# A change to a kernel

A Trainium2 kernel in Tile. Each change is traced through the code before it is run; then its result is given, and at the end why.

## The inputs

The reference program's inputs, by name, type and shape:

~~~text
x: float32 [128, 64, 128]
ctx_1024: float32 [128, 64, 128]
mask_1xS2_if1: int32 [1, 64]
L0_xattn_ln1_g: float32 [128]
L0_xattn_ln1_b: float32 [128]
L0_xattn_w_qkv: float32 [384, 128]
L0_xattn_w_prj1: float32 [128, 128]
L0_xattn_b_prj1: float32 [128]
L0_xattn_ln2_g: float32 [128]
L0_xattn_ln2_b: float32 [128]
L0_xattn_w_q: float32 [128, 128]
L0_xattn_w_kv: float32 [256, 128]
L0_xattn_w_prj2: float32 [128, 128]
L0_xattn_b_prj2: float32 [128]
L0_xattn_ln3_g: float32 [128]
L0_xattn_ln3_b: float32 [128]
L0_xattn_w_fc1: float32 [512, 128]
L0_xattn_b_fc1: float32 [512]
L0_xattn_w_fc2: float32 [128, 512]
L0_xattn_b_fc2: float32 [128]
L1_xattn_norm_w: float32 [128]
L1_xattn_Wq: float32 [128, 128]
L1_xattn_Wkv: float32 [256, 128]
L1_xattn_Wo: float32 [128, 128]
L2_xattn_Wqkv: float32 [128, 384]
L2_xattn_Wo1: float32 [128, 128]
L2_xattn_bo1: float32 [128]
L2_xattn_g1: float32 [128]
L2_xattn_b1: float32 [128]
L2_xattn_Wq: float32 [128, 128]
L2_xattn_Wk: float32 [128, 128]
L2_xattn_Wv: float32 [128, 128]
L2_xattn_Wo2: float32 [128, 128]
L2_xattn_bo2: float32 [128]
L2_xattn_g2: float32 [128]
L2_xattn_b2: float32 [128]
L2_xattn_W1: float32 [128, 512]
L2_xattn_bf1: float32 [512]
L2_xattn_W2: float32 [512, 128]
L2_xattn_bf2: float32 [128]
L2_xattn_g3: float32 [128]
L2_xattn_b3: float32 [128]
L3_xattn_Wqkv: float32 [128, 384]
L3_xattn_bqkv: float32 [384]
L3_xattn_Wos: float32 [128, 128]
L3_xattn_bos: float32 [128]
L3_xattn_Wq: float32 [128, 128]
L3_xattn_bq: float32 [128]
L3_xattn_Wkv: float32 [128, 256]
L3_xattn_bkv: float32 [256]
L3_xattn_Woc: float32 [128, 128]
L3_xattn_boc: float32 [128]
L3_xattn_W1: float32 [128, 512]
L3_xattn_b1: float32 [512]
L3_xattn_W2: float32 [512, 128]
L3_xattn_b2: float32 [128]
~~~

## The kernel

This version passes the check below.

~~~python
import collections
import types
from contextlib import ExitStack
import numpy as np
import concourse.bass as bass
import concourse.tile as tile
from concourse import mybir
from concourse._compat import with_exitstack
from concourse.masks import make_identity
F32 = mybir.dt.float32
F32R = mybir.dt.float32r
BF16 = mybir.dt.bfloat16
I32 = mybir.dt.int32
AF = mybir.ActivationFunctionType
ALU = mybir.AluOpType
AX = mybir.AxisListType
PSUM = bass.MemoryType.PSUM
P = 128
SEQ = 64
HEADS = 16
HD = 8
NT = 4
GT = NT * P
GB = GT // SEQ
NU = 2
SG = GB // NU
TU = SG * SEQ
NP = HEADS // 2
NPAIR = GB // 2
NC = NP // 2
HID = 512
NC4 = HID // P
SCALE = HD ** -0.5
BIG = 2.0 ** 100
NQ = 4
NK = HEADS // NQ
QUART = P // NK
R_PAD, R_MAX = 0, 49
R_STEP = 11
R_LAST = (3 * NK - 1) * R_STEP
R_RUN = 6
MQ = 16
MK = 32
LAG = 3
W_COLS = {
    0: dict(wq1=P, wk1=P, wv1=P, wo1=P, wq2=P, wk2=P, wv2=P, wo2=P, fc2=HID),
    1: dict(wq=P, wqr=P, wk=P, wkr=P, wv=P, wo=P),
}
W_COLS[2] = W_COLS[3] = W_COLS[0]
W_WIDTH = 4 * P + HID
W_PUT = {0: ("wq1", "wk1", "wq2", "wk2"), 1: ("wq", "wqr", "wk", "wkr")}
W_PUT[2] = W_PUT[3] = W_PUT[0]
W_KEPT = {n: [name for name in W_COLS[n] if name not in W_PUT[n]] for n in W_COLS}
COLS = ["L0_ln1_g", "L0_ln1_b", "L0_ln2_g", "L0_ln2_b", "L0_ln3_g", "L0_ln3_b", "L1_norm_w",
        "L2_g1", "L2_b1", "L2_g2", "L2_b2", "L3_bq1", "L3_bk1", "L3_bq2", "L3_bk2",
        "L3_bv1", "L3_bv2",
        *[f"L{n}_bf1_{c}" for n in (0, 2, 3) for c in range(NC4)]]
B_PUT = ("L3_bq1", "L3_bk1", "L3_bq2", "L3_bk2")
ROWS = ["L0_bo1", "L0_bo2", "L0_bf2", "L2_bo1", "L2_g1", "L2_b1", "L2_bo2", "L2_g2", "L2_b2", "L2_bf2",
        "L2_g3", "L2_b3", "L3_bo1", "L3_bo2", "L3_bf2"]
K_COS, K_SIN, K_CAUSAL, K_WIDTH = 0, 64, 128, 192
VO = 32
VW = 16
BUFS = dict(
    m=4, s=1, w=1, st=3, mv=3, rstd=3, xn=3, hT=3, ctx=3, t=2, mx=2, d=2, mt=2, ms=2, e=4, a=2, sums=2, inv=1, z=3, oT=2,
    mask_t=1, mask_q=1, mask_k=1, qk=4,
    qx=3, kx=2, v=2, mr=3,
)
LAID_OUT = ("qx", "kx", "v", "mr")
IN_TURN = [kind for kind in BUFS if kind != "m"]
class Buf:
    def __init__(self, kind=None):
        self.kind, self.writers, self.readers, self.users, self.t = kind, [], [], set(), None
class Part:
    def __init__(self, engine, us, run, block, form):
        self.engine, self.us, self.run, self.block, self.form = engine, us, run, block, form
        self.before, self.after = set(), []
class Plan:
    AFTER = dict(PE=0.3, DVE=0.15, ACT=0.15, POOL=0.15, SP=0.1)
    SWITCH, SAME, HURRY, HOLD_UP, DMA_LAG, KB_US, PERIOD, SAVED = 0.15, 3.0, 12.0, 0.4, 2.4, 350.0, 10.0, 3.0
    def __init__(self):
        self.parts, self.block, self.short = [], 0, []
    def add(self, engine, us, run, reads=(), writes=(), fresh=(), form=None, kb=0, hurry=False, lag=0.0):
        p = Part(engine, us, run, self.block, form)
        p.fresh, p.kb, p.hurry, p.lag = tuple(fresh), kb, hurry, lag
        for b in reads:
            p.before.update(b.writers)
        for b in writes:
            p.before.update(b.writers, b.readers)
        for b in reads:
            b.readers.append(p)
        for b in writes:
            if b.readers:
                b.writers, b.readers = [], []
            b.writers.append(p)
        for b in (*reads, *writes):
            if b.kind:
                b.users.add(p)
        p.before.discard(p)
        for q in p.before:
            q.after.append(p)
        self.parts.append(p)
        return p
    def end_of(self, block):
        return block * self.PERIOD - self.SAVED * sum(block > n for n in self.short)
    def length(self, p):
        return p.us + p.lag + (self.DMA_LAG + p.kb / self.KB_US if p.engine == "SP" else 0.0)
    def order(self):
        for p in reversed(self.parts):
            p.due = min([self.end_of(p.block), *(q.due - self.AFTER[p.engine] for q in p.after)]) - self.length(p)
        for n, p in enumerate(self.parts):
            p.key = p.due - (self.HURRY if p.hurry else 0.0), n
            p.waits, p.ready, p.held = len(p.before), 0.0, []
        free = {kind: [0.0] * n for kind, n in BUFS.items()}
        turn = {}
        for p in self.parts:
            p.need = collections.Counter(b.kind for b in p.fresh)
            p.turn = {}
            for kind in p.need:
                if kind in IN_TURN:
                    p.turn[kind] = turn.setdefault(kind, 0)
                    turn[kind] += 1
            for b in p.fresh:
                b.left, b.until = len(b.users), 0.0
                for q in b.users:
                    q.held.append(b)
        turn = dict.fromkeys(turn, 0)
        queues = {}
        for p in self.parts:
            if not p.waits:
                queues.setdefault(p.engine, []).append(p)
        engine_at, form_of, dma_at, now, out = {}, {}, 0.0, 0.0, []
        def begin_at(p):
            at = p.ready
            for kind, n in p.need.items():
                if p.turn.get(kind, turn.get(kind)) != turn.get(kind) or len(free[kind]) < n:
                    return None
                at = max(at, *free[kind][:n])
            return at
        while len(out) < len(self.parts):
            started, later = False, []
            for engine in list(queues):
                queue = queues[engine]
                if engine_at.get(engine, 0.0) > now + 1e-9:
                    later.append(engine_at[engine])
                    continue
                able, soon = [], []
                for p in queue:
                    at = begin_at(p)
                    if at is None:
                        continue
                    us = p.us + (self.SWITCH if p.form and p.form != form_of.get(engine) else 0.0)
                    key = p.key[0] - (self.SAME if p.form and p.form == form_of.get(engine) else 0.0), p.key[1]
                    if at <= now + 1e-9:
                        able.append((key, p, us))
                    else:
                        soon.append((at, key))
                        later.append(at)
                able.sort(key=lambda a: a[0])
                for key, p, us in able:
                    if any(k < key and at < now + us - self.HOLD_UP for at, k in soon):
                        continue
                    break
                else:
                    continue
                queue.remove(p)
                for kind in p.need:
                    if kind in turn:
                        turn[kind] += 1
                for b in p.fresh:
                    free[b.kind].pop(0)
                form_of[engine] = p.form or form_of.get(engine)
                p.at, p.us_ = now, us
                end = engine_at[engine] = now + us
                if engine == "SP":
                    dma_at = max(dma_at, end) + p.kb / self.KB_US
                    end = dma_at + self.DMA_LAG + p.lag
                for b in p.held:
                    b.left -= 1
                    b.until = max(b.until, end + self.AFTER[engine])
                    if not b.left:
                        free[b.kind].append(b.until)
                for q in p.after:
                    q.waits -= 1
                    q.ready = max(q.ready, end + (self.AFTER[engine] + (engine != "SP") * p.lag
                                                  if q.engine != engine or engine == "SP" else 0.0))
                    if not q.waits:
                        queues.setdefault(q.engine, []).append(q)
                out.append(p)
                started = True
            if not started:
                assert later, "the plan is stuck"
                now = min(later)
        self.span = now
        return out
@with_exitstack
def kernel_body(ctx, tc, x, ctxT, mask, w0, w1, w2, w3, f0, f2, f3, cols, rows, consts, factors, out):
    nc = tc.nc
    ng = x.shape[0] // GT
    cp = ctx.enter_context(tc.tile_pool(name="const", bufs=1))
    pools = {}
    for kind, n in BUFS.items():
        if kind in LAID_OUT:
            continue
        space = {"space": PSUM} if kind in ("m", "s", "w") else {}
        pools[kind] = ctx.enter_context(tc.tile_pool(name=f"p_{kind}", bufs=n, **space))
    def make(b, shape, dtype, name):
        b.t = pools[b.kind].tile(shape, dtype, tag=b.kind, name=name)
        return b.t
    x_dram = x.rearrange("(g t p) d -> g p t d", t=NT, p=P)
    out_dram = out.rearrange("(g t p) d -> g p t d", t=NT, p=P)
    xs = [cp.tile([P, NT, P], F32, tag=f"x{g}", name=f"x{g}") for g in range(ng)]
    col_sb = cp.tile([P, len(COLS)], F32, tag="cols", name="col_sb")
    col_put = cp.tile([P, len(B_PUT)], F32, tag="col_put", name="col_put")
    row_sb = cp.tile([P, len(ROWS) * P], F32, tag="rows", name="row_sb")
    const_sb = cp.tile([P, K_WIDTH], F32, tag="consts", name="const_sb")
    mask_i = cp.tile([P, SEQ], I32, tag="mask_i", name="mask_i")
    ws = [cp.tile([P, W_WIDTH], F32, tag=f"w{i}", name=f"w{i}") for i in range(2)]
    w_put = [cp.tile([P, 4, P], F32, tag=f"wp{i}", name=f"wp{i}") for i in range(2)]
    f_high, f_low = (cp.tile([P, HID], F32R, tag=f"f_{t}", name=f"f_{t}") for t in ("high", "low"))
    ident = cp.tile([P, P], F32, tag="ident", name="ident")
    ident_b = cp.tile([P, P], BF16, tag="ident_b", name="ident_b")
    nhalf = cp.tile([P, NT], F32, tag="nhalf", name="nhalf")
    wide = cp.tile([P, BUFS["kx"] + BUFS["qx"], NQ, GT], F32, tag="wide", name="wide")
    vbds = [cp.tile([P, NPAIR, HEADS, VO], F32, tag=f"v{i}", name=f"v{i}") for i in range(BUFS["v"])]
    minus = cp.tile([P, SEQ], BF16, tag="minus", name="minus")
    minus_row = cp.tile([P, 1], F32, tag="minus_row", name="minus_row")
    mrs = [cp.tile([P, NQ, TU], BF16, tag=f"mr{i}", name=f"mr{i}") for i in range(BUFS["mr"])]
    pad = cp.tile([P, SEQ], F32, tag="pad", name="pad")
    pick_q = cp.tile([SEQ, SEQ // MQ, P], BF16, tag="pick_q", name="pick_q")
    pick_k = cp.tile([SEQ, SEQ // MK, NK, MK], BF16, tag="pick_k", name="pick_k")
    self_sees = cp.tile([P, SEQ], F32, tag="self_sees", name="self_sees")
    plan = Plan()
    add = plan.add
    X = [Buf() for _ in range(ng)]
    W, WP = [Buf(), Buf()], [Buf(), Buf()]
    F, COL, COLP, CONST, MASKI, IDENT, IDENTB, PADS, MRS = (Buf() for _ in range(9))
    ROW = {name: Buf() for name in ROWS}
    MASKS = {"causal": Buf(), "self": Buf(), "cross": Buf()}
    PICKS = Buf()
    def wt(n, name):
        start = W_KEPT[n].index(name) * P
        return ws[n % 2][:, start:start + W_COLS[n][name]]
    def wp(n, name):
        return w_put[n % 2][:, W_PUT[n].index(name)]
    def load_weights(n, put):
        w = (w0, w1, w2, w3)[n]
        width, at = w.shape[1], 0
        for name, cols_in in W_COLS[n].items():
            if name.startswith("wo"):
                for h in range(2):
                    nc.sync.dma_start(
                        wt(n, name)[h * SEQ:(h + 1) * SEQ],
                        bass.AP(
                            tensor=w.tensor, offset=w.offset + at + h * P,
                            ap=[[VW * width, HEADS // 2], [width, HD], [1, P]],
                        ),
                    )
                at += 2 * P
            else:
                to = put.t[:, W_PUT[n].index(name)] if name in W_PUT[n] else wt(n, name)
                nc.sync.dma_start(to, w[:, at:at + cols_in])
                at += cols_in
    def put_weights(n, name, put):
        w = put.t[:, W_PUT[n].index(name)].rearrange("p (k h d) -> p k d h", k=NK, d=HD)
        to = wp(n, name).rearrange("p (k d h) -> p k d h", k=NK, d=HD)
        if name.startswith("wq"):
            nc.vector.tensor_scalar(to, w, SCALE, None, ALU.mult)
        else:
            nc.vector.tensor_copy(to, w)
    def plan_weights(n):
        put = Buf("xn")
        def load():
            make(put, [P, 4, P], F32, "put")
            load_weights(n, put)
        add("SP", 6.0, load, writes=[W[n % 2], put], fresh=[put], kb=700)
        for name in W_PUT[n]:
            add("DVE", 0.35, lambda name=name: put_weights(n, name, put), [put], [WP[n % 2]])
    def put_rows(to, of, width, per_head=True):
        step = of.ap[0][0]
        for k in range(NK):
            nc.sync.dma_start(to[k * QUART:(k + 1) * QUART], bass.AP(
                tensor=of.tensor, offset=of.offset + (k * QUART * step if per_head else 0),
                ap=[[step, HD], [HD * step if per_head else 0, NQ], [1, width]],
            ))
    def plan_mlp_weights(n):
        fc = Buf("xn")
        def load():
            nc.sync.dma_start(make(fc, [P, HID], F32, "fc"), {0: f0, 2: f2, 3: f3}[n])
        def terms():
            nc.vector.tensor_copy(f_high, fc.t)
            nc.vector.tensor_tensor(f_low, fc.t, f_high.bitcast(F32), ALU.subtract)
        add("SP", 0.45, load, writes=[fc], fresh=[fc], kb=256)
        add("DVE", 1.2, terms, [fc], [F])
    def col(name):
        i = COLS.index(name)
        return col_sb[:, i:i + 1]
    def row(name):
        i = ROWS.index(name)
        return row_sb[:, i * P:(i + 1) * P].unsqueeze(1).to_broadcast([P, NT, P])
    causal = const_sb[:, K_CAUSAL:K_CAUSAL + SEQ]
    by_seq = lambda m: m.unsqueeze(1).to_broadcast([P, GB, SEQ])
    rope_cos, rope_sin = (by_seq(const_sb[:, k:k + SEQ]) for k in (K_COS, K_SIN))
    masks = {
        name: (cp.tile([P, SEQ // MK, SEQ], BF16, tag=f"{name}_k", name=f"{name}_k"),
               cp.tile([P, SEQ // MQ, SEQ], BF16, tag=f"{name}_q", name=f"{name}_q"))
        for name in MASKS
    }
    def lay_out_picks():
        nc.vector.memset(pick_q, 0.0)
        row = pick_q.ap[0][0]
        for j in range(3):
            n = min(R_RUN, MQ - R_RUN * j)
            for b in range(SEQ // MQ):
                to = bass.AP(tensor=pick_q.tensor, offset=pick_q.offset + b * P + j * R_STEP + 1,
                             ap=[[row, SEQ], [3 * R_STEP, NK], [1, n]])
                at = MQ * b + R_RUN * j
                nc.vector.tensor_copy(to, ident[0:SEQ, at:at + n].unsqueeze(1).to_broadcast([SEQ, NK, n]))
        for b in range(SEQ // MK):
            nc.vector.tensor_copy(
                pick_k[:, b], ident[0:SEQ, MK * b:MK * (b + 1)].unsqueeze(1).to_broadcast([SEQ, NK, MK]))
    def plan_picks():
        pm = Buf("m")
        def turn():
            make(pm, [P, SEQ], F32, "pm")
            for b in range(SEQ // MQ):
                nc.tensor.matmul(pm.t, pick_q[:, b], ident_b[0:SEQ, 0:SEQ], start=b == 0, stop=b == SEQ // MQ - 1)
        def lay_out():
            for m in mrs:
                nc.vector.tensor_copy(
                    m.rearrange("p n (b q) -> p (n b) q", q=SEQ), pm.t.unsqueeze(1).to_broadcast([P, NQ * SG, SEQ]))
        add("DVE", 3.0, lay_out_picks, [IDENT], [PICKS])
        add("PE", 0.5, turn, [PICKS, IDENTB], [pm], [pm], "full")
        add("DVE", 2.6, lay_out, [pm], [MRS])
    def plan_mask(name, sees, reads):
        mt_, pm, pb, by_query, by_key = Buf("mask_t"), Buf("m"), Buf("m"), Buf("mask_q"), Buf("mask_k")
        def lay_out():
            m = make(mt_, [P, 2, SEQ], F32, "mask_t")
            nc.vector.tensor_scalar(m, sees.unsqueeze(1).to_broadcast([P, 2, SEQ]), 1.0, BIG, ALU.subtract, ALU.mult)
            nc.vector.tensor_copy(make(by_query, [P, SEQ], BF16, "mask_q"), m[:, 0, :])
        def turn():
            make(by_key, [P, SEQ], BF16, "mask_k")
            nc.tensor.transpose(make(pm, [P, P], F32, "pm"), mt_.t.rearrange("p e k -> p (e k)"), ident)
        def put():
            make(pb, [P, SEQ // MK + SEQ // MQ, SEQ], F32, "pb")
            for b in range(SEQ // MK):
                nc.tensor.matmul(pb.t[:, b], pick_k[:, b].rearrange("p k r -> p (k r)"), by_key.t[0:SEQ], start=True, stop=True)
            for b in range(SEQ // MQ):
                nc.tensor.matmul(pb.t[:, SEQ // MK + b], pick_q[:, b], by_query.t[0:SEQ], start=True, stop=True)
        def keep():
            nc.vector.tensor_copy(masks[name][0], pb.t[:, 0:SEQ // MK])
            nc.vector.tensor_scalar(masks[name][1], pb.t[:, SEQ // MK:], minus_row, None, ALU.subtract)
        add("DVE", 0.5, lay_out, reads, [mt_, by_query], [mt_, by_query])
        add("PE", 0.3, turn, [mt_, IDENT], [pm], [pm, by_key], "full")
        add("DVE", 0.3, lambda: nc.vector.tensor_copy(by_key.t, pm.t[:, 0:SEQ]), [pm], [by_key])
        add("PE", 0.6, put, [by_query, by_key, PICKS], [pb], [pb], "full")
        add("DVE", 0.8, keep, [pb, IDENT], [MASKS[name]])
    def lay_out_pads():
        nc.vector.tensor_copy(pad, mask_i)
        nc.vector.tensor_mul(self_sees, causal, pad)
    def plan_normalized(g, eps, rms=False):
        xg = xs[g]
        st, mv, rstd, xn = Buf("st"), Buf("mv"), Buf("rstd"), Buf("xn")
        def stats(ts):
            if ts[0] == 0:
                make(st, [P, NT, 6], F32, "st")
            for t in ts:
                nc.vector.bn_stats(st.t[:, t, :], xg[:, t, :])
        def gathered():
            make(mv, [P, NT, 2], F32, "mv")
            for t in range(NT):
                nc.vector.bn_aggr(mv.t[:, t, :], st.t[:, t, :])
        def spread():
            r = make(rstd, [P, NT], F32, "rstd")
            if rms:
                nc.gpsimd.tensor_tensor(r, mv.t[:, :, 0], mv.t[:, :, 0], ALU.mult)
                nc.gpsimd.tensor_tensor(r, r, mv.t[:, :, 1], ALU.add)
                nc.gpsimd.tensor_scalar(r, r, eps, None, ALU.add)
            else:
                nc.gpsimd.tensor_scalar(r, mv.t[:, :, 1], eps, None, ALU.add)
            nc.gpsimd.tensor_tensor(r, r, nhalf, ALU.pow)
        def scaled(ts):
            if ts[0] == 0:
                make(xn, [P, NT, P], F32, "xn")
            for t in ts:
                r = rstd.t[:, t:t + 1]
                if rms:
                    nc.vector.tensor_scalar(xn.t[:, t, :], xg[:, t, :], r, None, ALU.mult)
                else:
                    nc.vector.tensor_scalar(xn.t[:, t, :], xg[:, t, :], mv.t[:, t, 0:1], r, ALU.subtract, ALU.mult)
        for ts in ((0, 1), (2, 3)):
            add("DVE", 0.57, lambda ts=ts: stats(ts), [X[g]], [st], [st] if ts[0] == 0 else [])
        add("DVE", 0.65, gathered, [st], [mv], [mv])
        add("POOL", 1.7 if rms else 1.3, spread, [mv], [rstd], [rstd])
        add("DVE", 0.84, lambda: scaled((0, 1)), [X[g], mv, rstd], [xn], [xn])
        add("DVE", 0.84, lambda: scaled((2, 3)), [X[g], mv, rstd], [xn])
        return xn
    def plan_transposed(src, reads, dst, evacuate):
        pt = Buf("m")
        def turn():
            make(pt, [P, NT, P], F32, "pt")
            make(dst, [P, GT], F32, "turned")
            for t in range(NT):
                nc.tensor.transpose(pt.t[:, t, :], src()[:, t, :], ident)
        add("PE", 0.5, turn, [*reads, IDENT], [pt], [pt, dst], "full")
        add("ACT", 0.78, lambda: evacuate(dst.t, pt.t.rearrange("p t d -> p (t d)")), [pt], [dst])
    def plan_affine(g, xn, gain, bias):
        xg = xs[g]
        add("POOL", 1.28, lambda: nc.gpsimd.tensor_tensor(xg, xn.t, row(gain), ALU.mult), [xn, ROW[gain]], [X[g]])
        add("POOL", 1.28, lambda: nc.gpsimd.tensor_tensor(xg, xg, row(bias), ALU.add), [ROW[bias]], [X[g]])
    def plan_hidden(s, g, out_bias, kind="hT"):
        xg = xs[g]
        norm = s["norm"]
        if norm == "post_ln":
            xn = plan_normalized(g, s["post_eps"])
            plan_affine(g, xn, s["g"], s["b"])
        src, reads, xn = (lambda: xg), [X[g]], None
        if norm is not None:
            xn = plan_normalized(g, s["eps"], norm == "rms")
            src, reads = (lambda: xn.t), [xn]
        scale = col(s["g"]) if norm in ("ln", "rms", "post") and "g" in s else 1.0
        bias = col(s["b"]) if norm in ("ln", "post") and "b" in s else 0.0
        hT = Buf(kind)
        plan_transposed(src, [*reads, COL], hT,
                        lambda to, pt: nc.scalar.activation(to, pt, AF.Identity, scale=scale, bias=bias))
        if norm == "post":
            plan_affine(g, xn, s["g"], s["b"])
        if out_bias:
            add("POOL", 1.28, lambda: nc.gpsimd.tensor_tensor(xg, xg, row(out_bias), ALU.add), [ROW[out_bias]], [X[g]])
        return hT
    def in_sequences(a):
        return a.rearrange("p (b k) -> p b k", b=GB)
    def tokens_of(b):
        return slice(b * SEQ, (b + 1) * SEQ)
    def plan_operand(side, both, n, w, wr, src, bias=None, pad_by=None):
        a, b, r = Buf("m"), Buf("m"), Buf("t")
        to = lambda: both.t[:, side]
        def project(out, w, i, first=False):
            if first and i == 0:
                for pm in (a, b) if wr is not None else (a,):
                    make(pm, [P, GT], F32, "pm")
                if side == 0:
                    make(both, [P, 2, GT], F32, "qk")
                if wr is not None:
                    make(r, [P, GT], F32, "t")
            half = slice(i * TU, (i + 1) * TU)
            nc.tensor.matmul(out.t[:, half], w, src.t[:, half], start=True, stop=True)
        mine = Buf()
        done = lambda: both.users.add(plan.parts[-1])
        fresh = [a, *([both] if side == 0 else []), *([b, r] if wr is not None else [])]
        for i in range(2):
            add("PE", 0.48, lambda i=i: project(a, w, i, True), [src, WP[n % 2]], [a, r, both], [] if i else fresh, "full")
        if wr is not None:
            for i in range(2):
                add("PE", 0.48, lambda i=i: project(b, wr, i), [src, WP[n % 2]], [b, r], form="full")
            add("DVE", 0.7, lambda: nc.vector.tensor_tensor(
                in_sequences(to()), in_sequences(a.t), rope_cos, ALU.mult), [a, CONST], [mine])
            done()
            add("DVE", 0.7, lambda: nc.vector.tensor_tensor(
                in_sequences(r.t), in_sequences(b.t), rope_sin, ALU.mult), [b, CONST], [r])
            add("POOL", 1.28, lambda: nc.gpsimd.tensor_tensor(to(), to(), r.t, ALU.add), [r], [mine])
        elif pad_by is not None:
            add("DVE", 0.7, lambda: nc.vector.tensor_tensor(
                in_sequences(to()), in_sequences(a.t), by_seq(pad_by), ALU.mult), [a, PADS], [mine])
        elif bias is not None:
            add("ACT", 0.7, lambda: nc.scalar.activation(to(), a.t, AF.Identity, bias=bias), [a, COLP], [mine])
        else:
            add("ACT", 0.6, lambda: nc.scalar.copy(to(), a.t), [a], [mine])
        done()
        return mine
    counts = dict(kx=0, qx=0, v=0, mr=0)
    def next_of(kind):
        i = counts[kind] % BUFS[kind]
        counts[kind] += 1
        return i
    def plan_spread(both, k, q):
        kx, qx, placed = Buf("kx"), Buf("qx"), Buf()
        def place():
            i, j = next_of("kx"), BUFS["kx"] + next_of("qx")
            kx.t, qx.t = wide[:, i], wide[:, j]
            row = wide.ap[0][0]
            for h in range(NQ):
                to = bass.AP(
                    tensor=wide.tensor, offset=wide.offset + h * row + i * NQ * GT + h * GT,
                    ap=[[NQ * row, QUART], [(j - i) * NQ * GT, 2], [1, GT]],
                )
                nc.sync.dma_start(to, both.t[h::NQ])
        add("SP", 2.5, place, [k, q, both], [placed, kx, qx], [kx, qx], kb=512)
        return kx, qx
    def quarter(k, rows=QUART):
        return slice(k * QUART, k * QUART + rows)
    def score_steps(f, kp, to):
        both = [(i, c) for i in range(2) for c in range(2)]
        if f.mask:
            for b in range(SEQ // MK):
                keys = slice(b * MK, (b + 1) * MK)
                for i, c in both:
                    row = quarter(2 * kp + i)
                    yield (to[c * SEQ:(c + 1) * SEQ, i].rearrange("p t n k -> p (t n) k")[:, :, keys], masks[f.mask][0][row, b],
                           ident_b[row, row].unsqueeze(1).to_broadcast([QUART, 2 * NQ, MK]), b == 0, False)
                yield 1
        for t in range(2):
            for i, c in both:
                row, tokens = quarter(2 * kp + i), tokens_of(SG * f.u + 2 * t + c)
                yield (to[c * SEQ:(c + 1) * SEQ, i, t], f.both.t[row, 1, tokens], f.kx.t[row, :, tokens],
                       not f.mask, t == 1 or not f.mask)
            yield 4
    def weight_steps(f, kp, to):
        both = [(i, c) for i in range(2) for c in range(2)]
        for b in range(SEQ // MQ if f.mask else 1):
            queries = slice(b * MQ, (b + 1) * MQ) if f.mask else slice(None)
            for i, c in both:
                row = quarter(2 * kp + i)
                yield (to[c * SEQ:(c + 1) * SEQ, i].rearrange("p h n q -> p n h q")[:, :, :, queries],
                       masks[f.mask][1][row, b] if f.mask else minus[row],
                       f.mr.t[row].rearrange("p n (h c q) -> p c n h q", h=2, c=2)[:, c, :, :, queries], b == 0, False)
            yield 0.5 if f.mask else 2
        for h in range(2):
            for i, c in both:
                row, tokens = quarter(2 * kp + i), tokens_of(SG * f.u + 2 * h + c)
                yield (to[c * SEQ:(c + 1) * SEQ, i, h], f.both.t[row, 0, tokens], f.qx.t[row, :, tokens], False, h == 1)
            yield 4
    turns = Buf()
    def plan_pair(new, old):
        for step in range(2):
            sc, sw = Buf("s"), Buf("w")
            kn, ko = step, 1 - step
            def run(new=new, old=old, step=step, sc=sc, sw=sw, kn=kn, ko=ko):
                steps = []
                if new:
                    make(sc, [P, 2, 2, NQ, SEQ], F32, "sc")
                    if step == 0:
                        make(new.mx, [P, NU, NK, NQ], F32, "mx")
                    steps.append(score_steps(new, kn, sc.t))
                if old:
                    make(sw, [P, 2, 2, NQ, SEQ], F32, "sw")
                    if step == 0:
                        for e in old.es:
                            make(e, [P, 2, 2, NQ, SEQ], F32, "e")
                    steps.append(weight_steps(old, ko, sw.t))
                done = [0] * len(steps)
                while steps:
                    i = done.index(min(done))
                    for m in steps[i]:
                        if not isinstance(m, tuple):
                            done[i] += m
                            break
                        nc.tensor.matmul(m[0], m[1], m[2], start=m[3], stop=m[4])
                    else:
                        del steps[i], done[i]
            reads, writes, fresh, us = [], [turns], [], 0.1
            if new:
                reads += [new.both, new.kx, *new.given]
                writes += [sc]
                fresh += [sc, *([new.mx] if step == 0 else [])]
                us += 0.45
            if old:
                reads += [old.both, old.qx, old.mr, *old.given]
                writes += [sw]
                fresh += [sw, *(old.es if step == 0 else [])]
                us += 0.55
            plan.block = (old or new).block
            add("PE", us, run, reads, writes, fresh, "quarters", hurry=True)
            if new:
                plan.block = new.block
                add("DVE", 1.25, lambda sc=sc, kn=kn: nc.vector.tensor_reduce(
                    new.mx.t[:, :, 2 * kn:2 * kn + 2].rearrange("p t k h -> p k t h"), sc.t, AX.X, ALU.max
                ), [sc], [new.mx], hurry=True)
            if old:
                plan.block = old.block
                add("ACT", 1.02, lambda sw=sw, ko=ko: nc.scalar.activation(
                    old.es[ko].t.rearrange("p i h n q -> p (i h n q)"), sw.t.rearrange("p i h n q -> p (i h n q)"), AF.Exp
                ), [sw], [old.es[ko]], hurry=True)
        if new:
            plan.block = new.block
            plan_maxima(new)
        if old:
            plan.block = old.block
            plan_averages(old)
    def plan_maxima(f):
        d, mt, pmx, ms = Buf("d"), Buf("mt"), Buf("m"), Buf("ms")
        def split():
            make(mt, [P, NU, NK, 3, NQ], BF16, "mt")
            make(d, [P, NU, NK, NQ], F32, "d")
            to = [mt.t[:, :, :, i] for i in range(3)]
            nc.gpsimd.tensor_copy(to[0], f.mx.t)
            nc.gpsimd.tensor_tensor(d.t, f.mx.t, to[0], ALU.subtract)
            nc.gpsimd.tensor_copy(to[1], d.t)
            nc.gpsimd.tensor_tensor(to[2], d.t, to[1], ALU.subtract)
        def turn():
            make(pmx, [3 * HEADS, NU, P], BF16, "pmx")
            make(ms, [3 * HEADS, TU], BF16, "ms")
            for t in range(NU):
                nc.tensor.transpose(pmx.t[:, t, :], mt.t[:, t].rearrange("p k i h -> p (k i h)"), ident_b)
        def place():
            f.mr.t = mrs[next_of("mr")]
            nc.sync.dma_start(f.mr.t[0:R_LAST + 1:R_STEP], ms.t)
        add("POOL", 1.0, split, [f.mx], [mt, d], [mt, d])
        add("PE", 0.15, turn, [mt, IDENTB], [pmx], [pmx, ms], "maxima")
        add("ACT", 0.37, lambda: nc.scalar.copy(ms.t, pmx.t.rearrange("p t q -> p (t q)")), [pmx], [ms])
        add("SP", 0.87, place, [ms, MRS], [f.mr], [f.mr], kb=60)
    def plan_averages(f):
        av = Buf("m")
        a = f.a
        def average(part):
            if part[0] == 0:
                make(av, [P, NQ, P], F32, "av")
                if f.u == 0:
                    make(a, [P, NQ, NU, P], F32, "a")
            for i in part:
                for h in range(2):
                    for j in range(NQ):
                        n = NQ * i + j
                        v = n % 2 * NP + n // 2 % NC * 2 + n // 2 // NC
                        nc.tensor.matmul(
                            av.t[j * VO:(j + 1) * VO, i, h * SEQ:(h + 1) * SEQ],
                            f.vbd.t[:, 2 * f.u + h, v], f.es[i // 2].t[:, i % 2, h, j], start=True, stop=True,
                        )
        for part in ((0, 1), (2, 3)):
            add("PE", 0.43, lambda part=part: average(part), [*f.es, f.vbd], [av, a],
                [av, *([a] if f.u == 0 else [])] if part[0] == 0 else [], "averages")
        add("ACT", 0.6, lambda: nc.scalar.copy(a.t[:, :, f.u], av.t), [av], [a])
        if f.u == NU - 1:
            plan_out(f.s, f.g, a)
    def plan_divided(a):
        z, sums, inv, oT, moved, gathered, spread_ = Buf("z"), Buf("sums"), Buf("inv"), Buf("oT"), Buf(), Buf(), Buf()
        def move(part):
            if part[0] == 0:
                make(z, [P, 4, TU], F32, "z")
            for i in part:
                nc.sync.dma_start(z.t[i * QUART:(i + 1) * QUART], a.t[:, i].rearrange("p u t -> p (u t)"))
        def gather():
            nc.sync.dma_start(make(sums, [P, GT // HD], F32, "sums"), z.t[0::HD, 2:4])
        def scatter():
            nc.sync.dma_start(make(inv, [P, 2, TU], F32, "inv")[0::HD], sums.t)
        def spread():
            nc.sync.dma_start(z.t[:, 2:4], inv.t.rearrange("p c t -> p (c t)")[0::HD].unsqueeze(1).to_broadcast([HEADS, HD, GT]))
        def divide():
            make(oT, [P, NT, 2, SEQ], F32, "oT")
            x, r = (z.t[:, k:k + 2].rearrange("p c (t q) -> p c t q", t=NT) for k in (0, 2))
            nc.gpsimd.tensor_tensor(oT.t.rearrange("p t c q -> p c t q"), x, r, ALU.mult)
        for part in ((0, 1), (2, 3)):
            add("SP", 1.25, lambda part=part: move(part), [a], [z, moved], [z] if part[0] == 0 else [], kb=256, lag=1.0)
        add("SP", 0.65, gather, [moved], [sums, gathered], [sums], kb=32, lag=1.0)
        z.users.add(plan.parts[-1])
        add("DVE", 0.55, lambda: nc.vector.reciprocal(sums.t, sums.t), [gathered], [sums])
        add("SP", 0.65, scatter, [sums], [inv], [inv], kb=32, lag=1.0)
        add("SP", 0.65, spread, [inv], [z, spread_], kb=256, lag=1.5)
        add("POOL", 1.28, divide, [z, spread_], [oT], [oT], lag=2.0)
        return oT
    def plan_values(s, src):
        pv, vbd = Buf("m"), Buf("v")
        wv = wt(s["layer"], s["wv"])
        def project(part):
            if part[0] == 0:
                make(pv, [P, NPAIR, HEADS, HD], F32, "pv")
                vbd.t = vbds[next_of("v")]
            for i in part:
                nc.tensor.matmul(
                    pv.t[:, i].rearrange("p n d -> p (n d)"), src.t[:, i * P:(i + 1) * P], wv, start=True, stop=True)
        def place(c):
            half = slice(c * SEQ, (c + 1) * SEQ)
            nc.scalar.copy(vbd.t[half, :, :, c::4], pv.t[half])
        for part in ((0, 1), (2, 3)):
            add("PE", 0.44, lambda part=part: project(part), [src, W[s["layer"] % 2]], [pv, vbd],
                [pv, vbd] if part[0] == 0 else [], "full")
        for c in range(2):
            add("ACT", 1.08, lambda c=c: place(c), [pv], [vbd])
        return vbd
    def plan_close(s, g, po):
        def close():
            nc.vector.tensor_tensor(xs[g], po.t, xs[g], ALU.add)
        add("DVE", 0.7, close, [po], [X[g]])
        if s.get("last"):
            add("SP", 0.45, lambda: nc.sync.dma_start(out_dram[g], xs[g]), [X[g]], kb=256)
    def plan_out(s, g, a):
        oT, po = plan_divided(a), Buf("m")
        wo = wt(s["layer"], s["wo"])
        def project(ts):
            if ts[0] == 0:
                make(po, [P, NT, P], F32, "po")
            for t in ts:
                nc.tensor.matmul(po.t[:, t, :], oT.t[:, t].rearrange("p c q -> p (c q)"), wo, start=True, stop=True)
        for ts in ((0, 1), (2, 3)):
            add("PE", 0.48, lambda ts=ts: project(ts), [oT, W[s["layer"] % 2]], [po], [po] if ts[0] == 0 else [], "full")
        plan_close(s, g, po)
    def plan_value_bias(i):
        bv, pb = Buf("mask_t"), Buf("m")
        def spread():
            nc.vector.tensor_copy(make(bv, [P, P], F32, "bv"), col(f"L3_bv{i}").to_broadcast([P, P]))
        def fold():
            b = ROWS.index(f"L3_bo{i}") * P
            nc.vector.tensor_tensor(row_sb[:, b:b + P], row_sb[:, b:b + P], pb.t, ALU.add)
        add("DVE", 0.3, spread, [COL], [bv], [bv])
        add("PE", 0.5, lambda: nc.tensor.matmul(
            make(pb, [P, P], F32, "pb"), bv.t, wt(3, f"wo{i}"), start=True, stop=True), [bv, W[1]], [pb], [pb], "full")
        add("DVE", 0.4, fold, [pb], [ROW[f"L3_bo{i}"]])
    def plan_attention(s, g):
        n, src = s["layer"], None
        if s["cross"]:
            src = Buf("ctx")
            add("SP", 0.45, lambda: nc.sync.dma_start(
                make(src, [P, GT], F32, "ctx"), ctxT[:, g * GT:(g + 1) * GT]), writes=[src], fresh=[src], kb=256)
        hT = plan_hidden(s, g, s.get("bo"))
        src = src or hT
        turned = lambda name: wp(n, s[name]) if name in s else None
        bias = lambda name: col_put[:, B_PUT.index(s[name]):B_PUT.index(s[name]) + 1] if name in s else None
        a, both = Buf("a"), Buf("qk")
        k = plan_operand(0, both, n, wp(n, s["wk"]), turned("wkr"), src, bias("bk"), pad if s["mask"] == "cross" else None)
        q = plan_operand(1, both, n, wp(n, s["wq"]), turned("wqr"), hT, bias("bq"))
        kx, qx = plan_spread(both, k, q)
        vbd = plan_values(s, src)
        block = plan.block
        given = [MASKS[s["mask"]], IDENTB] if s["mask"] else []
        given.append(MRS)
        for u in range(NU):
            f = types.SimpleNamespace(
                s=s, g=g, u=u, block=block, mask=s["mask"], both=both, kx=kx, qx=qx, vbd=vbd, a=a,
                given=[k, q, *given], mx=Buf("mx"), mr=Buf("mr"), es=[Buf("e"), Buf("e")],
            )
            halves_on.append(f)
            plan_pair(f, halves_on.popleft() if len(halves_on) > LAG else None)
    halves_on = collections.deque()
    def finish_attention():
        while halves_on:
            plan_pair(None, halves_on.popleft())
    def plan_mlp(s, g):
        n = s["layer"]
        plan.short.append(plan.block)
        hT = plan_hidden(s, g, s["bf2"], "t")
        high, low, po = Buf("hT"), Buf("ctx"), Buf("m")
        fc2 = wt(n, "fc2")
        def terms():
            make(high, [P, GT], F32R, "high")
            make(low, [P, GT], F32R, "low")
            nc.vector.tensor_copy(high.t, hT.t)
            nc.vector.tensor_tensor(low.t, hT.t, high.t.bitcast(F32), ALU.subtract)
        add("DVE", 1.3, terms, [hT], [high, low], [high, low])
        hs, parts = [Buf("e"), Buf("e")], []
        for i, h in enumerate(hs):
            pm = Buf("sw"[i])
            def first(i=i, pm=pm, h=h):
                make(pm, [P, 2, GT], F32, "pm")
                make(h, [P, 2, GT], F32, "h")
                for c in range(2):
                    at = (2 * i + c) * P
                    for j, (f, b) in enumerate(((f_low, high), (f_high, low), (f_high, high))):
                        nc.tensor.matmul(pm.t[:, c], f[:, at:at + P], b.t, start=j == 0, stop=j == 2)
            add("PE", 1.42, first, [high, low, F], [pm, h], [pm, h], "full")
            for c in range(2):
                parts.append(Buf())
                add("ACT", 0.7, lambda i=i, c=c, pm=pm, h=h: nc.scalar.activation(
                    h.t[:, c], pm.t[:, c], s["act"], bias=col(f"L{n}_bf1_{2 * i + c}")), [pm], [parts[-1]])
                h.users.add(plan.parts[-1])
        def second(k):
            if k == 0:
                make(po, [P, NT, P], F32, "po")
            for t in range(NT):
                nc.tensor.matmul(
                    po.t[:, t, :], hs[k // 2].t[:, k % 2, t * P:(t + 1) * P], fc2[:, k * P:(k + 1) * P],
                    start=k == t == 0, stop=k == NC4 - 1 and t == NT - 1,
                )
        for k in range(NC4):
            add("PE", 0.92, lambda k=k: second(k), [parts[k], W[n % 2]], [po], [po] if k == 0 else [], "full")
            hs[k // 2].users.add(plan.parts[-1])
        def close():
            nc.vector.tensor_tensor(xs[g], po.t, xs[g], ALU.add)
        add("DVE", 0.7, close, [po], [X[g]])
        if s.get("last"):
            add("SP", 0.45, lambda: nc.sync.dma_start(out_dram[g], xs[g]), [X[g]], kb=256)
    first = dict(wq="wq1", wk="wk1", wv="wv1", wo="wo1", cross=False)
    second = dict(wq="wq2", wk="wk2", wv="wv2", wo="wo2", cross=True)
    stages = [
        dict(layer=0, **first, norm="ln", eps=1e-5, g="L0_ln1_g", b="L0_ln1_b", mask="causal", bo="L0_bo1"),
        dict(layer=0, **second, norm="ln", eps=1e-5, g="L0_ln2_g", b="L0_ln2_b", mask=None, bo="L0_bo2"),
        dict(layer=0, act=AF.Gelu, norm="ln", eps=1e-5, g="L0_ln3_g", b="L0_ln3_b", bf2="L0_bf2", last=False),
        dict(layer=1, wq="wq", wqr="wqr", wk="wk", wkr="wkr", wv="wv", wo="wo", cross=True, rope=True,
             norm="rms", eps=1e-6, g="L1_norm_w", mask=None),
        dict(layer=2, **first, norm=None, mask="self", bo="L2_bo1"),
        dict(layer=2, **second, norm="post", eps=1e-5, g="L2_g1", b="L2_b1", mask="cross", bo="L2_bo2"),
        dict(layer=2, act=AF.Gelu, norm="post", eps=1e-5, g="L2_g2", b="L2_b2", bf2="L2_bf2", last=False),
        dict(layer=3, **first, norm="post_ln", post_eps=1e-6, eps=1e-6, g="L2_g3", b="L2_b3", mask=None,
             bq="L3_bq1", bk="L3_bk1", bo="L3_bo1"),
        dict(layer=3, **second, norm="ln", eps=1e-6, mask=None,
             bq="L3_bq2", bk="L3_bk2", bo="L3_bo2"),
        dict(layer=3, act=AF.Gelu_apprx_tanh, norm="ln", eps=1e-6, bf2="L3_bf2", last=True),
    ]
    stages = stages[STAGES]
    stages[-1]["last"] = True
    make_identity(nc, ident)
    nc.gpsimd.memset(nhalf, -0.5)
    nc.vector.tensor_copy(ident_b, ident)
    for i in range(BUFS["kx"] + BUFS["qx"]):
        (nc.gpsimd if i % 2 else nc.vector).memset(wide[:, i], 0.0)
    for v in vbds:
        nc.gpsimd.memset(v, 0.0)
        for c in range(2):
            nc.gpsimd.memset(v[c * SEQ:(c + 1) * SEQ, :, :, 2 + c:3 + c], 1.0)
    plan.block = -2
    add("SP", 0.45, lambda: nc.sync.dma_start(xs[0], x_dram[0]), writes=[X[0]], kb=256)
    add("SP", 0.45, lambda: nc.sync.dma_start(col_sb, cols), writes=[COL], kb=60)
    plan_weights(stages[0]["layer"])
    plan.block = -1
    nc.vector.tensor_reduce(minus_row, ident[:, 0:R_LAST + 1:R_STEP], AX.X, ALU.add)
    nc.vector.tensor_scalar(minus, minus_row.to_broadcast([P, SEQ]), -1.0, None, ALU.mult)
    def load_constants():
        nc.sync.dma_start(const_sb[:, K_CAUSAL:], consts[:, K_CAUSAL:K_WIDTH])
        put_rows(const_sb[:, K_COS:K_CAUSAL], consts[:, K_COS:K_CAUSAL], K_CAUSAL, False)
        nc.sync.dma_start(mask_i, mask.to_broadcast([P, SEQ]))
        i = COLS.index(B_PUT[0])
        put_rows(col_put, cols[:, i:i + len(B_PUT)], len(B_PUT))
    def scale_bias():
        for i in (0, 2):
            nc.vector.tensor_scalar(col_put[:, i:i + 1], col_put[:, i:i + 1], SCALE, None, ALU.mult)
    add("SP", 0.5, load_constants, writes=[CONST, MASKI, COLP], kb=200)
    add("DVE", 0.4, scale_bias, [COLP], [COLP])
    plan_picks()
    plan_mask("causal", causal, [CONST])
    plan.block = 1
    add("SP", 0.45, lambda: nc.sync.dma_start(row_sb, rows.to_broadcast([P, len(ROWS) * P])), writes=list(ROW.values()), kb=960)
    plan.block = 6
    add("DVE", 0.6, lay_out_pads, [CONST, MASKI], [PADS])
    plan_mask("self", self_sees, [PADS])
    plan_mask("cross", pad, [PADS])
    block = 1
    for n, s in enumerate(stages):
        if n and stages[n - 1]["layer"] != s["layer"]:
            plan.block = block - 6
            plan_weights(s["layer"])
        if s["layer"] == 3 and "act" not in s and not s["cross"]:
            plan.block = block - 2
            for i in (1, 2):
                plan_value_bias(i)
        if "act" in s:
            finish_attention()
            plan.block = block - 3
            plan_mlp_weights(s["layer"])
        for g in range(ng):
            if n == 0 and g:
                plan.block = block - 2
                add("SP", 0.45, lambda g=g: nc.sync.dma_start(xs[g], x_dram[g]), writes=[X[g]], kb=256)
            plan.block = block
            (plan_mlp if "act" in s else plan_attention)(s, g)
            block += 1
    finish_attention()
    for p in plan.order():
        p.run()
STAGES = slice(None)
def _tail(a):
    return a.reshape(NC4, P, -1).transpose(1, 0, 2).reshape(P, -1)
def _turned(w):
    return w.reshape(HEADS, 2, HD // 2, -1)[:, ::-1].reshape(P, -1)
def _by_half(w):
    out = np.zeros((NU, NC, 2, VW, w.shape[1]), w.dtype)
    out[:, :, :, :HD] = w.reshape(NU, NC, 2, HD, -1)
    return out.reshape(NU, P, -1).transpose(1, 0, 2).reshape(P, -1)
def _by_head_of_pair():
    return np.arange(P).reshape(2, NC, 2, HD).transpose(2, 1, 0, 3).reshape(-1)
def _constants():
    f = np.float32
    half = HD // 2
    inv = (f(1.0) / f(10000.0) ** (np.arange(half, dtype=f) / f(half))).astype(f)
    ang = (np.arange(SEQ, dtype=f)[None, :] * inv[:, None]).astype(f)
    of = np.arange(P) % HD
    cos = np.cos(ang).astype(f)[of % half]
    sin = np.sin(ang).astype(f)[of % half] * np.where(of < half, f(-1), f(1))[:, None]
    causal = np.tile(np.tril(np.ones((SEQ, SEQ), f)), (2, 1))
    spread = np.zeros((P, NU, 2 * NC, VW), f)
    for c in range(2 * NC):
        for h in range(NU):
            spread[NU * c + h:3 * HEADS:HEADS, h, c, :HD] = 1
    return np.ascontiguousarray(np.concatenate([cos, sin, causal, spread.reshape(P, -1)], axis=1).astype(f))
def _factors():
    one, minus_one = 0x3F80, 0xBF80
    keys = np.zeros((P, 2, TU), np.uint16)
    for e in range(2):
        keys[R_MAX + 3 * e:R_MAX + 3 * e + 3, e] = minus_one
    queries = np.zeros((P, TU), np.uint16)
    queries[R_PAD] = one
    return np.ascontiguousarray(np.concatenate([keys.reshape(P, -1), queries], axis=1)).view(np.float32)
def _arrays(inputs):
    a = {k: np.asarray(v) for k, v in inputs.items()}
    L = [{k[len(f"L{n}_xattn_"):]: v for k, v in a.items() if k.startswith(f"L{n}_xattn_")} for n in range(4)]
    cat = lambda *parts: np.ascontiguousarray(np.concatenate(parts, axis=1))
    wv = lambda w: w[:, _by_head_of_pair()]
    wo = _by_half
    q, k, v = np.split(L[0]["w_qkv"].T, 3, axis=1)
    k2, v2 = np.split(L[0]["w_kv"].T, 2, axis=1)
    w0 = cat(q, k, wv(v), wo(L[0]["w_prj1"].T), L[0]["w_q"].T, k2, wv(v2), wo(L[0]["w_prj2"].T),
             _tail(L[0]["w_fc2"].T))
    q, k, v = L[1]["Wq"], L[1]["Wkv"][:P], L[1]["Wkv"][P:]
    w1 = cat(q.T, _turned(q).T, k.T, _turned(k).T, wv(v.T), wo(L[1]["Wo"].T))
    q, k, v = np.split(L[2]["Wqkv"], 3, axis=1)
    w2 = cat(q, k, wv(v), wo(L[2]["Wo1"]), L[2]["Wq"], L[2]["Wk"], wv(L[2]["Wv"]), wo(L[2]["Wo2"]),
             _tail(L[2]["W2"]))
    q, k, v = np.split(L[3]["Wqkv"], 3, axis=1)
    k2, v2 = np.split(L[3]["Wkv"], 2, axis=1)
    w3 = cat(q, k, wv(v), wo(L[3]["Wos"]), L[3]["Wq"], k2, wv(v2), wo(L[3]["Woc"]), _tail(L[3]["W2"]))
    f0, f2, f3 = (np.ascontiguousarray(w) for w in (L[0]["w_fc1"].T, L[2]["W1"], L[3]["W1"]))
    v = {f"L0_{k}": L[0][k] for k in ("ln1_g", "ln1_b", "ln2_g", "ln2_b", "ln3_g", "ln3_b")}
    v["L0_bo1"], v["L0_bo2"], v["L0_bf2"] = L[0]["b_prj1"], L[0]["b_prj2"], L[0]["b_fc2"]
    v["L1_norm_w"] = L[1]["norm_w"]
    v |= {f"L2_{k}": L[2][k] for k in ("g1", "b1", "g2", "b2", "g3", "b3", "bo1", "bo2", "bf2")}
    v["L3_bq1"], v["L3_bk1"], v["L3_bv1"] = np.split(L[3]["bqkv"], 3)
    v["L3_bq2"] = L[3]["bq"]
    v["L3_bk2"], v["L3_bv2"] = np.split(L[3]["bkv"], 2)
    for i in (1, 2):
        v[f"L3_bv{i}_0"], v[f"L3_bv{i}_1"] = _by_half(v[f"L3_bv{i}"][:, None]).T
    v["L3_bo1"], v["L3_bo2"], v["L3_bf2"] = L[3]["bos"], L[3]["boc"], L[3]["b2"]
    for n, b in ((0, L[0]["b_fc1"]), (2, L[2]["bf1"]), (3, L[3]["b1"])):
        v |= {f"L{n}_bf1_{c}": b[c * P:(c + 1) * P] for c in range(NC4)}
    x = a["x"]
    return {
        "x": np.ascontiguousarray(x.reshape(-1, P)),
        "ctxT": np.ascontiguousarray(a["ctx_1024"].reshape(-1, P).T),
        "mask": np.ascontiguousarray(a["mask_1xS2_if1"]),
        "w0": w0, "w1": w1, "w2": w2, "w3": w3, "f0": f0, "f2": f2, "f3": f3,
        "cols": np.ascontiguousarray(np.stack([v[k] for k in COLS], axis=1)),
        "rows": np.ascontiguousarray(np.concatenate([v[k] for k in ROWS])[None, :]),
        "consts": _constants(), "factors": _factors(),
    }
def _program(arrays):
    import concourse.bacc as bacc
    nc = bacc.Bacc("TRN2", target_bir_lowering=False, num_devices=1)
    args = [
        nc.dram_tensor(f"in_{k}_dram", v.shape, mybir.dt.from_np(v.dtype), kind="ExternalInput").ap()
        for k, v in arrays.items()
    ]
    args.append(nc.dram_tensor("out_0_dram", arrays["x"].shape, F32, kind="ExternalOutput").ap())
    with tile.TileContext(nc) as tc, tc.manual_schedule():
        kernel_body(tc, *args)
    return nc
def kernel(**inputs):
    from concourse.bass_utils import run_bass_kernel_spmd as run
    arrays = _arrays(inputs)
    nc = _program(arrays)
    r = run(nc, [{f"in_{k}_dram": v for k, v in arrays.items()}], core_ids=[0])
    return r.results[0]["out_0_dram"].reshape(inputs["x"].shape)
~~~

## The check

Each version is built for the chip and then run in the instruction-level simulator with its race detector on. The run must end, and the outputs must be finite and agree with the reference within bounds. A version can fail by a data race, a semaphore race, a deadlock, NaN or inf, wrong values, a read of memory that it has not written, or a refusal by the build. The simulator fills memory that was never written with NaN and refuses most reads of bytes that still belong to an earlier tile. Tile gives a tile its slot at its first write; tiles of one tag take their slots in the order in which the code first writes them, while other ready work may be reordered; a deadlock over slots is found when the kernel is built.

## Change 1, to the kernel above

~~~diff
--- before.py
+++ after.py
@@ -38,6 +38,7 @@
 R_PAD, R_MAX = 0, 49
 R_STEP = 11
 R_LAST = (3 * NK - 1) * R_STEP
+AHEAD = 3
 R_RUN = 6
 MQ = 16
 MK = 32
@@ -221,6 +222,7 @@
     ident = cp.tile([P, P], F32, tag="ident", name="ident")
     ident_b = cp.tile([P, P], BF16, tag="ident_b", name="ident_b")
     nhalf = cp.tile([P, NT], F32, tag="nhalf", name="nhalf")
+    zero = cp.tile([P, 1], F32, tag="zero", name="zero")
     wide = cp.tile([P, BUFS["kx"] + BUFS["qx"], NQ, GT], F32, tag="wide", name="wide")
     vbds = [cp.tile([P, NPAIR, HEADS, VO], F32, tag=f"v{i}", name=f"v{i}") for i in range(BUFS["v"])]
     minus = cp.tile([P, SEQ], BF16, tag="minus", name="minus")
@@ -709,6 +711,7 @@
         k = plan_operand(0, both, n, wp(n, s["wk"]), turned("wkr"), src, bias("bk"), pad if s["mask"] == "cross" else None)
         q = plan_operand(1, both, n, wp(n, s["wq"]), turned("wqr"), hT, bias("bq"))
         kx, qx = plan_spread(both, k, q)
+        begun.append(kx)
         vbd = plan_values(s, src)
         block = plan.block
         given = [MASKS[s["mask"]], IDENTB] if s["mask"] else []
@@ -721,6 +724,7 @@
             halves_on.append(f)
             plan_pair(f, halves_on.popleft() if len(halves_on) > LAG else None)
     halves_on = collections.deque()
+    begun = []
     def finish_attention():
         while halves_on:
             plan_pair(None, halves_on.popleft())
@@ -789,17 +793,18 @@
     stages[-1]["last"] = True
     make_identity(nc, ident)
     nc.gpsimd.memset(nhalf, -0.5)
+    nc.gpsimd.memset(zero, 0.0)
     nc.vector.tensor_copy(ident_b, ident)
     for i in range(BUFS["kx"] + BUFS["qx"]):
-        (nc.gpsimd if i % 2 else nc.vector).memset(wide[:, i], 0.0)
+        nc.scalar.copy(wide[:, i].rearrange("p n t -> p (n t)"), zero.to_broadcast([P, NQ * GT]))
     for v in vbds:
         nc.gpsimd.memset(v, 0.0)
         for c in range(2):
             nc.gpsimd.memset(v[c * SEQ:(c + 1) * SEQ, :, :, 2 + c:3 + c], 1.0)
     plan.block = -2
-    add("SP", 0.45, lambda: nc.sync.dma_start(xs[0], x_dram[0]), writes=[X[0]], kb=256)
+    add("SP", 0.45, lambda: nc.sync.dma_start(xs[0], x_dram[0]), writes=[X[0]], kb=500)
+    plan_weights(stages[0]["layer"])
     add("SP", 0.45, lambda: nc.sync.dma_start(col_sb, cols), writes=[COL], kb=60)
-    plan_weights(stages[0]["layer"])
     plan.block = -1
     nc.vector.tensor_reduce(minus_row, ident[:, 0:R_LAST + 1:R_STEP], AX.X, ALU.add)
     nc.vector.tensor_scalar(minus, minus_row.to_broadcast([P, SEQ]), -1.0, None, ALU.mult)
@@ -816,8 +821,6 @@
     add("DVE", 0.4, scale_bias, [COLP], [COLP])
     plan_picks()
     plan_mask("causal", causal, [CONST])
-    plan.block = 1
-    add("SP", 0.45, lambda: nc.sync.dma_start(row_sb, rows.to_broadcast([P, len(ROWS) * P])), writes=list(ROW.values()), kb=960)
     plan.block = 6
     add("DVE", 0.6, lay_out_pads, [CONST, MASKI], [PADS])
     plan_mask("self", self_sees, [PADS])
@@ -838,9 +841,14 @@
         for g in range(ng):
             if n == 0 and g:
                 plan.block = block - 2
-                add("SP", 0.45, lambda g=g: nc.sync.dma_start(xs[g], x_dram[g]), writes=[X[g]], kb=256)
+                add("SP", 0.45, lambda g=g: nc.sync.dma_start(xs[g], x_dram[g]), begun[max(0, g - AHEAD):][:1] if g > 1 else [],
+                    [X[g]], kb=500)
             plan.block = block
             (plan_mlp if "act" in s else plan_attention)(s, g)
+            if n == g == 0:
+                plan.block = 2
+                add("SP", 0.5, lambda: nc.sync.dma_start(row_sb, rows.to_broadcast([P, len(ROWS) * P])), begun,
+                    list(ROW.values()), kb=2000)
             block += 1
     finish_attention()
     for p in plan.order():
~~~

### Trace

1. The diff, hunk by hunk.
 - `AHEAD = 3` is a new constant.
 - `zero` is a new [128, 1] F32 tile in the const pool, with its own tag.
 - `begun.append(kx)` in `plan_attention`, with `begun = []` beside `halves_on`, collects the kx Bufs.
 - `nc.gpsimd.memset(zero, 0.0)` is added. The zeroing of `wide[:, i]` moves from Pool/Vector memsets to `nc.scalar.copy` from a broadcast of `zero`.
 - `plan_weights(stages[0]["layer"])` moves ahead of the `col_sb` load, and the x0 load gets kb=500.
 - The `row_sb` load at block 1 is removed from the preamble.
 - The x loads for g > 0 gain a read of one `begun` Buf.
 - The `row_sb` load is added again after `plan_attention` of n == g == 0, with reads `begun` and writes all of ROW.

2. `AHEAD` and `begun`. The list is made before the stage loop runs, and `plan_attention` is called only in that loop, so the closure finds the name. The slice `begun[max(0, g - AHEAD):][:1]` is evaluated when `add` is called, before group g's own attention is planned. At g = 1 it gives `[]`. At g = 2 `begun` holds two entries and the slice is entry 0. At g = 3 it is entry 0 again, and at g = 4 it is entry 1. No trip indexes past the end, since g − 3 is below the g entries then present.

3. Could the extra reader of a kx Buf make the plan stick? `add` puts the x load into `b.users`, so a kx slot is freed only after that load. BUFS["kx"] is 2. Group 2's kx needs group 0's slot back. The users of kx0 include the loads of x2 and x3 and the row load. The loads of x2 and x3 wait only for kx0's writer, `place` of group 0, because X[g] has no earlier users. In the middle, group 4's kx needs kx2's slot, and kx2's added user is the load of x5, which waits only for `place` of group 2. No cycle is visible, and the last trips repeat the pattern.

4. The zeroing of `wide`. `wide[:, i]` is [128, 4, 512], rearranged to [128, 2048]. `zero.to_broadcast([P, NQ * GT])` is [128, 2048] also. Both are F32 in SBUF, and ScalarE may read and write SBUF; a plain copy is among the operations that the Trainium skill's ScalarE page lists. `zero` is written by the Pool memset earlier in program order, so the dependency is tracked. BUFS["kx"] + BUFS["qx"] is 5, so slots 0 to 4 are all covered, as before. Later DMAs into `wide` follow those copies in program order, since nothing from the plan runs before `plan.order()`. The extra space is a [128, 1] tile, so it is small.

5. `plan_weights` ahead of `col_sb`. `plan_weights` uses W, WP and an "xn" Buf, none of which needs COL. Readers of COL, such as `plan_transposed(src, [*reads, COL], hT, ...)`, are added later, in the stage loop. COL therefore has its writer registered before every reader. This closes.

6. The row load: who reads ROW first, and is its writer registered by then? Inside the loop, `(plan_mlp if "act" in s else plan_attention)(s, g)` runs first, and the new `add("SP", 0.5, lambda: nc.sync.dma_start(row_sb, ...), begun, list(ROW.values()), kb=2000)` follows it. Stage 0 is `dict(layer=0, **first, norm="ln", ..., bo="L0_bo1")`.
 - `plan_attention` calls `plan_hidden(s, g, s.get("bo"))`, so out_bias is "L0_bo1".
 - The norm is "ln", so neither `plan_affine` call runs. The last branch is `if out_bias: add("POOL", 1.28, lambda: nc.gpsimd.tensor_tensor(xg, xg, row(out_bias), ALU.add), [ROW[out_bias]], [X[g]])`.
 - For g = 0 this `add` comes before the row load's `add`.

7. What edges does `add` form? For the Pool part, `for b in reads: p.before.update(b.writers)` uses ROW["L0_bo1"].writers, which is an empty list, since the preamble load has been removed and no other code writes ROW so early (`plan_value_bias` is layer 3). So it does not wait for the load. It is then appended to ROW["L0_bo1"].readers. For the row load, `for b in writes: p.before.update(b.writers, b.readers)` brings that Pool part into its `before`. The plan treats the load as a write after a read, so the load must come after the Pool part.

8. Can the scheduler still emit the load first by luck? In `order`, a part enters its queue only when `waits` reaches zero. The load's `waits` counts the Pool part and `place` of group 0. The Pool part is appended to `out` before the load becomes ready. `for p in plan.order(): p.run()` therefore emits the Pool add of `row_sb` columns 0 to 127 ahead of the DMA on every order. Could Tile reverse them? Tile orders by the traced accesses: a read traced before the write is a write-after-read pair, so the DMA waits for the read.

9. Are those bytes written by anything else first? `row_sb` is a const tile with tag "rows"; its writers are the `dma_start` and, for layer 3 only, `fold`. No memset touches it. `row("L0_bo1")` reads `row_sb[:, 0:128]` broadcast over NT. So at group 0 the add reads never-written SBUF, and the tile at that point has had no first write to give it a slot. The result goes into `xs[0]`, the residual of every later stage.

10. Do later groups suffer? For g = 1 and on, ROW["L0_bo1"].writers holds the load, because `add` appended it there with `b.writers.append(p)`, after the reset at `if b.readers`. Those readers wait correctly. Only group 0 of stage 0 is hit, with all 512 of its rows.

11. Weighing. The copies into `wide`, the `begun` dependencies and the reordered weight load all close. The row load is planned after its first reader, and the plan's own bookkeeping forces the wrong order on every schedule. The first thing met is the Pool add's read of `row_sb` with no earlier write. NaN in group 0's output would be only the consequence of that read if it were let through. The forecast is a failure by a read of memory that was never written.

Verdict before the run: it reads memory that it has not written, or goes out of bounds (chance of passing: 3 in 100).

### Result

The version read memory that it had not written, or went out of bounds.

~~~text
RuntimeError: Attempt to read data for sbuf tensor row_sb_150 (id: 24) accessed memory that's uninitialized
~~~

## Trying a fix

Steps 6 to 9 found it: `row_sb_150` is `row_sb`, read by group 0's `L0_bo1` add before its load is planned. The repair must plan the load before that add and, to keep the wait on `place`, after `kx` exists, so both move behind `begun.append(kx)`.

~~~diff
--- before.py
+++ after.py
@@ -704,5 +704,5 @@
             add("SP", 0.45, lambda: nc.sync.dma_start(
                 make(src, [P, GT], F32, "ctx"), ctxT[:, g * GT:(g + 1) * GT]), writes=[src], fresh=[src], kb=256)
-        hT = plan_hidden(s, g, s.get("bo"))
+        hT = plan_hidden(s, g, None)
         src = src or hT
         turned = lambda name: wp(n, s[name]) if name in s else None
@@ -713,4 +713,12 @@
         kx, qx = plan_spread(both, k, q)
         begun.append(kx)
+        if len(begun) == 1:
+            block, plan.block = plan.block, 2
+            add("SP", 0.5, lambda: nc.sync.dma_start(row_sb, rows.to_broadcast([P, len(ROWS) * P])), [kx],
+                list(ROW.values()), kb=2000)
+            plan.block = block
+        if s.get("bo"):
+            add("POOL", 1.28, lambda: nc.gpsimd.tensor_tensor(xs[g], xs[g], row(s["bo"]), ALU.add),
+                [ROW[s["bo"]]], [X[g]])
         vbd = plan_values(s, src)
         block = plan.block
@@ -846,8 +854,4 @@
             plan.block = block
             (plan_mlp if "act" in s else plan_attention)(s, g)
-            if n == g == 0:
-                plan.block = 2
-                add("SP", 0.5, lambda: nc.sync.dma_start(row_sb, rows.to_broadcast([P, len(ROWS) * P])), begun,
-                    list(ROW.values()), kb=2000)
             block += 1
     finish_attention()
~~~

The load now enters `ROW["L0_bo1"].writers` before the bias add reads that Buf, so the plan emits the DMA first. Keys, queries and `place` of group 0 use `hT`, not the biased `xs[0]`, so no cycle arises. The moved add still follows the norm's reads of `X[g]` and precedes `plan_close`. No tile is added. The remaining risk is a second fault, in the new order or in the copies into `wide`, that the first one hid; it looks small. Chance of passing: 90 in 100.

The patched version passed the check.

The run confirms that the load, planned ahead of its first reader, cures the fault in the simulator; the patched version was not run on a chip. The change's wait on `place` stays, and group 0's bias add now waits through the load for it. Another place to mend: with STAGES starting at the "post_ln" stage, `plan_affine` inside `plan_hidden` would again read ROW before the load is planned.

## Why change 1 failed

The deciding rule comes from the code: `add` takes a reader's predecessors from `b.writers` at that moment, so a writer added later can only follow that reader. Before the change the row load stood in the preamble, ahead of the stage loop, and so ahead of each reader of ROW.

On a chip (not run) the failing version would be harmed too: by the code, group 0's residual adds whatever bytes `row_sb` held, and the bias arrives after its use.

The trace in hindsight. Steps 6 to 8 decided it, and they hold. One line is false: step 1 says that the x loads for g > 0 gain a read of a `begun` Buf, but `if g > 1 else []` gives the load of x1 none, as step 2 has it; the verdict does not rest on it. The recounts agree: 2 + 3 = 5 slots of `wide`, and x2 and x3 take entry 0 of `begun` while x4 takes entry 1. The passing run settles, for the simulator only and for the hunks together, the doubts of steps 3 to 5: the `begun` edges of the x loads, the ScalarE zeroing of `wide` and the moved `plan_weights` all stay in the patched version. Step 8's remark that Tile keeps the traced read ahead of the DMA rests on Tile's dependency tracking, not on a printed line, and the failing run agrees with it.

To carry over. When a load is moved in a plan that derives its edges from parts already added, check that the load is added before the first part that reads its buffer, including readers inside a helper called just above it.
